# A change to a kernel

A Trainium2 kernel in Tile. Each change is traced through the code before it is run; then its result is given, and at the end why.

## The inputs

The reference program's inputs, by name, type and shape:

~~~text
x: float32 [2708, 512]
adj: float32 [2708, 2708]
L0_gnn_W: float32 [512, 512]
L0_gnn_b: float32 [512]
L2_gnn_W_sa: float32 [512, 512]
L2_gnn_a_sa: float32 [1, 1024]
L2_gnn_W_gcnb: float32 [512, 512]
L2_gnn_b_gcnb: float32 [512]
L2_gnn_Wa: float32 [1, 1024]
L2_gnn_ba: float32 [1]
L2_gnn_Wb: float32 [1, 1024]
L2_gnn_bb: float32 [1]
L3_gnn_weight: float32 [512, 512]
~~~

## The kernel

This version passes the check below. Parts that the changes do not touch are left out, as marked.

~~~python
from contextlib import ExitStack, contextmanager
import concourse.bass as bass
import concourse.tile as tile
from concourse import mybir
from concourse.masks import make_identity
from concourse._compat import with_exitstack
F32 = mybir.dt.float32
F32R = mybir.dt.float32r
BF16 = mybir.dt.bfloat16
F16 = mybir.dt.float16
I32 = mybir.dt.int32
AF = mybir.ActivationFunctionType
ALU = mybir.AluOpType
AX = mybir.AxisListType
PSUM = bass.MemoryType.PSUM
DRAM = bass.MemoryType.DRAM
P = 128
LN_EPS = 1e-5
HEAD_EPS = 1e-12
SUM_EPS = 1e-5
SLOPE = 0.01
MASKED = 1e30
WHOLE128 = 1.5 * 2.0**30
ROOM = (0, 9, 8, 7, 7, 6, 6, 6, 5, 5, 5, 5, 5, 4, 4, 4, 4, 4, 4, 4, 4, 1)
DIRECT = {1: (0, 1), 2: (0,), 3: (0,), 5: (0,), 8: (0,), 9: (0,),
          13: (0,), 14: (0,), 15: (0,), 16: (0,), 17: (0,)}
GROUPS = (
    (1,), (2, 3), (4, 5, 6), (7, 8, 9), (10, 11, 12), (13, 14, 15), (16, 17, 18), (19, 20), (21,),
)
WHOLE3 = 5
AHEAD3 = 5
FETCHES3 = 3
def over_partitions(row: bass.AP, n: int):
    return bass.AP(tensor=row.tensor, offset=row.offset, ap=[[0, P], [1, n]])
@with_exitstack
def dense_layers(
    ctx: ExitStack,
    tc: tile.TileContext,
    x: bass.AP,
    adj: bass.AP,
    adj_t: bass.AP,
    w0_t: bass.AP,
    b0: bass.AP,
    w_sa: bass.AP,
    a_sa: bass.AP,
    w_gcnb: bass.AP,
    b_gcnb: bass.AP,
    wa: bass.AP,
    ba: bass.AP,
    wb: bass.AP,
    bb: bass.AP,
    w3_t: bass.AP,
    out: bass.AP,
):
    nc = tc.nc
    N, D = x.shape
    KC = D // P
    NB = -(-N // P)
    W = 2 * P
    NG = -(-N // W)
    CH = 3
    NFULL = N // P
    AHEAD = 6
    PREP = 2
    def rows(b: int) -> int:
        return min(P, N - b * P)
    def width(g: int) -> int:
        return min(W, N - g * W)
    def blocks(g: int):
        return [b for b in (2 * g, 2 * g + 1) if b < NB]
    parts = [(j, min(CH, NFULL - j), P) for j in range(0, NFULL, CH)]
    if N % P:
        parts.append((NFULL, 1, N % P))
    NPART = len(parts)
    PER_LAYER = NG * NPART
    const = ctx.enter_context(tc.tile_pool(name="const", bufs=1))
    feat = ctx.enter_context(tc.tile_pool(name="feat", bufs=1))
    fa_ctx = ctx.enter_context(ExitStack())
    stream = ctx.enter_context(tc.tile_pool(name="stream", bufs=AHEAD + 1))
    work = ctx.enter_context(tc.tile_pool(name="work", bufs=2))
    small = ctx.enter_context(tc.tile_pool(name="small", bufs=4))
    ps_mm = ctx.enter_context(tc.tile_pool(name="ps_mm", bufs=6, space=PSUM))
    ps_sm = ctx.enter_context(tc.tile_pool(name="ps_sm", bufs=2, space=PSUM))
    fb = [feat.tile([P, D], F32, tag=f"fb{b}", name=f"fb{b}") for b in range(NB)]
    fc = [feat.tile([P, D], F32, tag=f"fc{b}", name=f"fc{b}") for b in range(NB)]
    fa_pool = fa_ctx.enter_context(tc.tile_pool(name="feat_a", bufs=1))
    fa = [fa_pool.tile([P, D], F32, tag=f"fa{b}", name=f"fa{b}") for b in range(NB)]
    ident = const.tile([P, P], F32, name="ident")
    make_identity(nc, ident)
    ident_b = const.tile([P, P], BF16, name="ident_b")
    nc.vector.tensor_copy(ident_b, ident)
    ones = const.tile([P, 1], F32, name="ones")
    nc.vector.memset(ones, 1.0)
    half = const.tile([P, NB], F32, name="half")
    nc.vector.memset(half, 0.5)
    neg_half = const.tile([P, 1], F32, name="neg_half")
    nc.vector.memset(neg_half, -0.5)
    b0_row = const.tile([P, D], F32, name="b0_row")
    nc.scalar.dma_start(b0_row, over_partitions(b0, D))
    bg_row = const.tile([P, D], F32, name="bg_row")
    nc.scalar.dma_start(bg_row, over_partitions(b_gcnb, D))
    ba_col = const.tile([P, 1], F32, name="ba_col")
    nc.scalar.dma_start(ba_col, over_partitions(ba, 1))
    bb_col = const.tile([P, 1], F32, name="bb_col")
    nc.scalar.dma_start(bb_col, over_partitions(bb, 1))
    row_sum = const.tile([P, NB], F32, name="row_sum")
    row_cnt = const.tile([P, NB], F32, name="row_cnt")
    dinv = const.tile([P, NB], F32, name="dinv")
    head = const.tile([P, NB], F32, name="head")
    rdeg = const.tile([P, NB], F32, name="rdeg")
    nc.vector.memset(row_sum, 1.0)
    nc.vector.memset(row_cnt, 1.0)
    cols = const.tile([P, NB, 6], F32, name="cols")
    nc.vector.memset(cols, 1.0)
    chunk_of = {}
    issued = [0]
    def load_until(k: int):
        while issued[0] <= min(k, 4 * PER_LAYER - 1):
            i = issued[0]
            g, part = divmod(i % PER_LAYER, NPART)
            j0, nj, r = parts[part]
            w = width(g)
            t = stream.tile([P, CH, W], F32, tag="adj", name=f"adj{i}")
            nc.sync.dma_start(
                t[:r, :nj, :w],
                adj_t[j0 * P : j0 * P + (nj - 1) * P + r, g * W : g * W + w].rearrange(
                    "(j p) i -> p j i", p=r
                ),
            )
            chunk_of[i] = t
            issued[0] += 1
    def run_layer(layer: int, products, prep, finish):
        base = layer * PER_LAYER
        ready = {}
        acc = {}
        for k in range(PER_LAYER):
            for q in range(k, min(k + PREP, PER_LAYER - 1) + 1):
                if q not in ready:
                    load_until(base + q + (AHEAD - PREP))
                    ready[q] = prep(*divmod(q, NPART), chunk_of.pop(base + q))
            g, part = divmod(k, NPART)
            operands = ready.pop(k)
            if part == 0:
                acc = {
                    b: [ps_mm.tile([P, D], F32, tag="mm", name=f"l{layer}_{n}_{b}") for n in products]
                    for b in blocks(g)
                }
            j0, nj, r = parts[part]
            for jj in range(nj):
                j = j0 + jj
                for ib, b in enumerate(blocks(g)):
                    m = rows(b)
                    for ps, terms in zip(acc[b], operands):
                        for n, (lhs, rhs) in enumerate(terms):
                            nc.tensor.matmul(
                                ps[:m, :],
                                lhs[:r, jj, ib * P : ib * P + m],
                                rhs[j][:r, :],
                                start=(j == 0 and n == 0),
                                stop=(j == NB - 1 and n == len(terms) - 1),
                            )
            if part == NPART - 1:
                for b in blocks(g):
                    finish(b, *acc[b])
    def transposed(pool, src, b: int, dt, eye, name: str):
        m = rows(b)
        ps = ps_sm.tile([P, KC, P], dt, tag="sm", name=f"{name}p{b}")
        for k in range(KC):
            nc.tensor.transpose(ps[:, k, :m], src[:m, k * P : (k + 1) * P], eye[:m, :m])
        t = pool.tile([P, KC, P], dt, tag=name, name=f"{name}{b}", bufs=2)
        nc.scalar.copy(t[:, :, :m], ps[:, :, :m])
        return t
    def project(xt, b: int, weight, name: str):
        m = rows(b)
        ps = ps_mm.tile([P, D], F32, tag="mm", name=f"{name}{b}")
        for k in range(KC):
            nc.tensor.matmul(
                ps[:m, :], xt[:, k, :m], weight[:, k, :], start=(k == 0), stop=(k == KC - 1)
            )
        return ps
    def as_row(dst, src, name: str):
        for b0_ in range(0, NB, KC):
            ps = ps_sm.tile([P, KC * P], F32, tag="sm", name=f"{name}{b0_}")
            n = 0
            for b in range(b0_, min(b0_ + KC, NB)):
                m = rows(b)
                nc.tensor.transpose(
                    ps[:, n : n + m], src(b)[:m].to_broadcast([m, P]), ident[:m, :m]
                )
                n += m
            nc.scalar.copy(dst[:, b0_ * P : b0_ * P + n], ps[:, :n])
    def layernorm(dst, t, m: int, name: str):
        st = small.tile([P, 6], F32, tag="st", name=f"st_{name}")
        nc.vector.bn_stats(st[:m], t[:m])
        mv = small.tile([P, 2], F32, tag="mv", name=f"mv_{name}")
        nc.vector.bn_aggr(mv[:m], st[:m])
        rs = small.tile([P, 1], F32, tag="rs", name=f"rs_{name}")
        nc.vector.tensor_scalar(rs[:m], mv[:m, 1:2], LN_EPS, None, op0=ALU.add)
        nc.gpsimd.tensor_tensor(rs[:m], rs[:m], neg_half[:m], op=ALU.pow)
        nc.vector.tensor_scalar(
            dst[:m], t[:m], mv[:m, 0:1], rs[:m], op0=ALU.subtract, op1=ALU.mult
        )
    def weights(dst, src):
        nc.scalar.dma_start(dst, src.rearrange("(k p) o -> p k o", p=P))
    with tc.tile_pool(name="pre0", bufs=1) as pre:
        w0 = pre.tile([P, KC, D], F32, name="w0")
        weights(w0, w0_t)
        for b in range(NB):
            m = rows(b)
            nc.scalar.dma_start(fb[b][:m], x[b * P : b * P + m, :])
            ar = pre.tile([P, N], F32, tag="arow", name=f"arow{b}", bufs=2)
            nc.sync.dma_start(ar[:m], adj[b * P : b * P + m, :])
            xt = transposed(pre, fb[b], b, F32, ident, "xt0_")
            ps = project(xt, b, w0, "y0_")
            nc.scalar.activation(ar[:m], ar[:m], AF.Copy, accum_out=row_sum[:m, b : b + 1])
            nc.vector.tensor_scalar(
                ar[:m], ar[:m], 0.0, 0.0, op0=ALU.is_gt, op1=ALU.add,
                accum_out=row_cnt[:m, b : b + 1],
            )
            dc = dinv[:m, b : b + 1]
            nc.vector.tensor_scalar(dc, row_sum[:m, b : b + 1], 1.0, None, op0=ALU.add)
            nc.gpsimd.tensor_tensor(dc, dc, neg_half[:m], op=ALU.pow)
            nc.vector.tensor_scalar(fc[b][:m], ps[:m], dc, None, op0=ALU.mult)
            nc.vector.tensor_tensor(fb[b][:m], fb[b][:m], b0_row[:m], op=ALU.add)
        nc.gpsimd.tensor_tensor(head, row_cnt, half, op=ALU.pow)
        nc.vector.tensor_scalar(head, head, HEAD_EPS, None, op0=ALU.max)
        nc.vector.reciprocal(head, head)
        nc.vector.tensor_tensor(rdeg, row_cnt, head, op=ALU.mult)
        nc.vector.tensor_tensor(rdeg, rdeg, row_sum, op=ALU.add)
        nc.vector.reciprocal(rdeg, rdeg)
    def finish0(b, ps):
        m = rows(b)
        t = work.tile([P, D], F32, tag="t", name=f"t0_{b}")
        nc.vector.tensor_tensor(t[:m], ps[:m], fc[b][:m], op=ALU.add)
        nc.vector.scalar_tensor_tensor(
            t[:m], t[:m], dinv[:m, b : b + 1], fb[b][:m], op0=ALU.mult, op1=ALU.add
        )
        layernorm(fa[b], t, m, f"0_{b}")
    run_layer(0, ["y"], lambda g, part, a: [[(a, fc)]], finish0)
    with tc.tile_pool(name="l1", bufs=1) as l1:
        head_row = l1.tile([P, N], F32, name="head_row")
        as_row(head_row, lambda b: head[:, b : b + 1], "head_")
        def prep1(g, part, a):
            j0, nj, r = parts[part]
            w = width(g)
            inc = l1.tile([P, CH, W], F32, tag="inc", name=f"inc{g}_{part}", bufs=PREP + 2)
            row = head_row[:r, None, g * W : g * W + w].to_broadcast([r, nj, w])
            av = a[:r, :nj, :w]
            nc.vector.scalar_tensor_tensor(
                inc[:r, :nj, :w], av, 0.0, row, op0=ALU.is_gt, op1=ALU.mult
            )
            nc.vector.tensor_tensor(inc[:r, :nj, :w], inc[:r, :nj, :w], av, op=ALU.add)
            return [[(inc, fa)]]
        def finish1(b, ps):
            m = rows(b)
            t = work.tile([P, D], F32, tag="t", name=f"t1_{b}")
            nc.vector.scalar_tensor_tensor(
                t[:m], ps[:m], rdeg[:m, b : b + 1], fa[b][:m], op0=ALU.mult, op1=ALU.add
            )
            layernorm(fb[b], t, m, f"1_{b}")
        run_layer(1, ["e"], prep1, finish1)
    with tc.tile_pool(name="l2", bufs=1) as l2:
        sl_row = l2.tile([P, N], F32, name="sl_row")
        with tc.tile_pool(name="pre2", bufs=1) as pre:
            wsa = pre.tile([P, KC, D], F32, name="wsa")
            weights(wsa, w_sa)
            wg = pre.tile([P, KC, D], F32, name="wg")
            weights(wg, w_gcnb)
            a_rows = pre.tile([P, 2 * D], F32, name="a_rows")
            nc.scalar.dma_start(a_rows, over_partitions(a_sa, 2 * D))
            vrows = pre.tile([4 * KC, P], F32, name="vrows")
            nc.scalar.dma_start(vrows[: 2 * KC], wa.rearrange("o (c q) -> (o c) q", q=P))
            nc.scalar.dma_start(vrows[2 * KC :], wb.rearrange("o (c q) -> (o c) q", q=P))
            vec = pre.tile([P, 6, KC], F32, name="vec")
            pv = ps_sm.tile([P, KC * P], F32, tag="sm", name="pv")
            nc.tensor.transpose(pv[:, : 4 * KC], vrows, ident[: 4 * KC, : 4 * KC])
            nc.vector.tensor_copy(vec[:, 0:4, :].rearrange("p t k -> p (t k)"), pv[:, : 4 * KC])
            for s in range(2):
                for k in range(KC):
                    scr = work.tile([P, D], F32, tag="t", name=f"scr{s}_{k}")
# ... lines 281 to 284 left out
            for b in range(NB):
# ... lines 286 to 289 left out
                pc = ps_sm.tile([P, KC * P], F32, tag="sm", name=f"pc{b}")
# ... lines 291 to 300 left out
        with tc.tile_pool(name="main2", bufs=2) as main:
            sums = {}
            def prep2(g, part, a):
# ... lines 304 to 306 left out
                if part == 0:
                    sums[g] = [
                        main.tile([P, W], F32, tag=f"sum_{n}", name=f"sum_{n}{g}") for n in "eab"
                    ]
                se, sa, sb = sums[g]
                z = main.tile([P, CH, W], F32, tag="z", name=f"z{g}_{part}", bufs=2)
# ... lines 313 to 319 left out
                e = main.tile([P, CH, W], F32, tag="e", name=f"e{g}_{part}", bufs=PREP + 2)
# ... lines 321 to 339 left out
            def finish2(b, p_b, p_a):
                m = rows(b)
                g, ib = divmod(b, 2)
                pc = ps_sm.tile([P, KC * P], F32, tag="sm", name=f"ps2_{b}")
# ... lines 344 to 347 left out
                att = small.tile([P, 4], F32, tag="att", name=f"att{b}")
# ... lines 349 to 355 left out
                t = work.tile([P, D], F32, tag="t", name=f"t2_{b}")
# ... lines 357 to 368 left out
    l3 = ctx.enter_context(tc.tile_pool(name="l3", bufs=1))
    xw = [l3.tile([P, D], F32R, tag=f"xw{b}", name=f"xw{b}") for b in range(NB)]
    with tc.tile_pool(name="pre3", bufs=1) as pre:
        bw = pre.tile([P, KC, D], BF16, name="bw")
        for k in range(KC):
            w3 = pre.tile([P, D], F32, tag="w3", name=f"w3_{k}")
            nc.scalar.dma_start(w3, w3_t[k * P : (k + 1) * P, :])
            neg = pre.tile([P, D], F32, tag="neg", name=f"neg{k}")
# ... lines 377 to 380 left out
        for b in range(NB):
            m = rows(b)
            bx = pre.tile([P, D], BF16, tag="bx", name=f"bx{b}", bufs=2)
# ... lines 384 to 387 left out
    def prep3(g, part, a):
        j0, nj, r = parts[part]
        w = width(g)
        av = a[:r, :nj, :w]
        hi = l3.tile([P, CH, W], F32R, tag="hi", name=f"hi{g}_{part}", bufs=PREP + 2)
        lo = l3.tile([P, CH, W], F32R, tag="lo", name=f"lo{g}_{part}", bufs=PREP + 2)
        nc.scalar.copy(hi[:r, :nj, :w], av)
        nc.vector.tensor_tensor(
            lo[:r, :nj, :w], av, hi[:r, :nj, :w].bitcast(F32), op=ALU.subtract
        )
        return [[(lo, xw), (hi, xw)]]
    def finish3(b, ps):
        m = rows(b)
        t = work.tile([P, D], F32, tag="t", name=f"t3_{b}")
        nc.vector.scalar_tensor_tensor(
            t[:m], ps[:m], 0.0, fb[b][:m], op0=ALU.max, op1=ALU.add
        )
        o = work.tile([P, D], F32, tag="o", name=f"o{b}")
        layernorm(o, t, m, f"3_{b}")
        nc.scalar.dma_start(out[b * P : b * P + m, :], o[:m])
    run_layer(3, ["o"], prep3, finish3)
@with_exitstack
def sparse_layers(ctx, tc, x, adj, adj_t, w0_t, b0, w_sa, a_sa, w_gcnb, b_gcnb, wa, ba, wb, bb, w3_t,
                  out, over):
    nc = tc.nc
    N, D = x.shape
    KC = D // P
    NB = -(-N // P)
    PAD = N
    FW = D + 4
    def rows(b: int) -> int:
        return min(P, N - b * P)
    def direct(b: int):
        return tuple(range(NB)) if b == 0 else DIRECT.get(b, ())
    def tiles(b: int) -> int:
        return len(direct(b)) + ROOM[b]
    const = ctx.enter_context(tc.tile_pool(name="s_const", bufs=1))
    feat = ctx.enter_context(tc.tile_pool(name="s_feat", bufs=1))
    small = ctx.enter_context(tc.tile_pool(name="s_small", bufs=4))
    dram = ctx.enter_context(tc.tile_pool(name="s_dram", bufs=1, space=DRAM))
    f = [feat.tile([P, FW], F32, tag=f"f{b}", name=f"f{b}") for b in range(NB)]
    f0_other = feat.tile([P, FW], F32, tag="f0_other", name="f0_other")
    first = [f[0], f0_other]
    packed = [feat.tile([P, NB, P], F32, tag="a0", name="a0")] + [
        feat.tile([P, tiles(b), rows(b)], F32, tag=f"a{b}", name=f"a{b}") for b in range(1, NB)
    ]
    index_of = {
        g[0]: const.tile([P, sum(ROOM[b] for b in g)], I32, tag=f"i{g[0]}", name=f"i{g[0]}")
# ... lines 436 to 441 left out
    y_rows = dram.tile([PAD + P, D], F32, tag="y_rows", name="y_rows")
    x1_rows = dram.tile([PAD + P, D], F32, tag="x1_rows", name="x1_rows")
    x2_rows = dram.tile([PAD + P, FW], F32, tag="x2_rows", name="x2_rows")
    xw_rows = dram.tile([PAD + P, D], F16, tag="xw_rows", name="xw_rows")
    ident = const.tile([P, P], F32, name="s_ident")
    make_identity(nc, ident)
    ones = const.tile([P, 1], F32, name="s_ones")
    nc.vector.memset(ones, 1.0)
    ones_b = const.tile([P, 1], BF16, name="s_ones_b")
    nc.vector.memset(ones_b, 1.0)
    neg_half = const.tile([P, 1], F32, name="s_neg_half")
    nc.vector.memset(neg_half, -0.5)
    row_sum = const.tile([P, NB], F32, name="s_row_sum")
    nc.vector.memset(row_sum, 1.0)
    dinv = const.tile([P, NB], F32, name="s_dinv")
    rdeg = const.tile([P, NB], F32, name="s_rdeg")
    found = const.tile([P, NB], F32, name="s_found")
    nc.vector.memset(found, 0.0)
    dia = const.tile([P, NB], F32, name="s_dia")
    dia_own = const.tile([P, NB], F32, name="s_dia_own")
    nc.vector.memset(dia_own, 0.0)
    dia_pos = const.tile([P, NB], F32, name="s_dia_pos")
    own0 = const.tile([P, NB], F32, name="s_own0")
    own1 = const.tile([P, NB], F32, name="s_own1")
    head0_row = const.tile([P, P], F32, name="s_head0_row")
    vl_row = const.tile([P, D], F32, name="s_vl_row")
    for t in (*f, f0_other):
        nc.vector.memset(t[:, D + 1 :], 0.0)
    def own_by_itself(b: int) -> bool:
        return b not in direct(b)
    def gathered(pool, dst_w: int, src, b: int, i: int, dtype=F32):
        t = pool.tile([P, FW if dst_w > D else D], dtype, tag="xg", name=f"xg{b}_{i}")
        nc.gpsimd.indirect_dma_start(
            out=t[:, :dst_w], out_offset=None, in_=src[:, :],
            in_offset=bass.IndirectOffsetOnAxis(ap=index[b][:, i : i + 1], axis=0),
        )
        return t
    @contextmanager
    def in_order():
# ... lines 481 to 485 left out
        for i in traced[start:]:
            if i.engine in ahead:
                tc.add_manual_dep(
# ... lines 489 to 495 left out
    def rsqrt_of(dst, v, m: int, n: int, name: str):
        r = small.tile([P, 2, 4], F32, tag="rsqs", name=f"rsqs_{name}")
        r0, r1 = r[:m, 0, :n], r[:m, 1, :n]
        nc.scalar.activation(r0, v, AF.Sqrt)
        newton(dst, v, r0, r1, n)
    def newton(dst, v, r0, r1, n: int):
        nc.vector.reciprocal(r0, r0)
        if n == 1:
            nc.vector.scalar_tensor_tensor(r1, r0, v, r0, op0=ALU.mult, op1=ALU.mult)
        else:
            nc.vector.tensor_tensor(r1, r0, v, op=ALU.mult)
            nc.vector.tensor_tensor(r1, r1, r0, op=ALU.mult)
        nc.vector.tensor_scalar(r1, r1, -0.5, 1.5, op0=ALU.mult, op1=ALU.add)
        nc.vector.tensor_tensor(dst, r0, r1, op=ALU.mult)
    def layernorm(dst, t, m: int, name: str, on_pool: bool = False, on_act: bool = False):
        st = small.tile([P, 6], F32, tag="st", name=f"st_{name}")
        nc.vector.bn_stats(st[:m], t[:m])
        mv = small.tile([P, 2], F32, tag="mv", name=f"mv_{name}")
        nc.vector.bn_aggr(mv[:m], st[:m])
        rs = small.tile([P, 2], F32, tag="rs", name=f"rs_{name}")
# ... lines 516 to 531 left out
    ps_mm = l01_ps.enter_context(tc.tile_pool(name="s_ps_mm", bufs=2, reuse_waits="tile", space=PSUM))
    l0_ps = ctx.enter_context(ExitStack())
    ps_t = l0_ps.enter_context(
        tc.tile_pool(name="s_ps_t", bufs=1, side="right", reuse_waits="tile", space=PSUM)
    )
    ps_s = l0_ps.enter_context(
        tc.tile_pool(name="s_ps_s", bufs=1, side="right", reuse_waits="tile", space=PSUM)
    )
    l01 = ctx.enter_context(ExitStack())
    heads = l01.enter_context(tc.tile_pool(name="s_heads", bufs=1, reuse_waits="tile"))
    head_row = heads.tile([P, N], F32, name="s_head_row")
    with tc.tile_pool(name="s_pre", bufs=1) as pre:
        TM = max(ROOM)
        TS = max(sum(ROOM[b] for b in g) for g in GROUPS)
        GM = max(len(g) for g in GROUPS)
        NT = NB + 3
        CUT = (NB // 2) * P
        arows = {}
        row_sums = pre.tile([P, NB, 2], F32, name="s_row_sums")
        def place_of_x(b: int):
            return f[b] if b else first[1]
        def load(b: int):
            m = rows(b)
            arows[b] = []
            for c0, c1 in ((0, CUT), (CUT, N)):
                ar = pre.tile([P, CUT], F32, tag="arow", name=f"arow{b}_{c0}", bufs=4)
                nc.sync.dma_start(ar[:m, : c1 - c0], adj[b * P : b * P + m, c0:c1])
                arows[b].append(ar[:m, : c1 - c0])
        def load_x(b: int):
            m = rows(b)
            nc.sync.dma_start(place_of_x(b)[:m, :D], x[b * P : b * P + m, :])
            nc.sync.dma_start(packed[0][:m, b, :], adj_t[b * P : b * P + m, 0:P])
# ... lines 564 to 567 left out
        w0 = pre.tile([P, KC, D], F32, name="s_w0")
        nc.scalar.dma_start(w0, w0_t.rearrange("(k p) o -> p k o", p=P))
        zero = pre.tile([P, D], F32, tag="y", name="s_zero", bufs=3)[:, :P]
# ... lines 571 to 577 left out
        masked = pre.tile([P, FW - D], F32, name="s_masked")
# ... lines 579 to 582 left out
        tri = pre.tile([P, P], F32, name="s_tri")
# ... lines 584 to 588 left out
        step = pre.tile([P, P], BF16, name="s_step")
# ... lines 590 to 593 left out
        off_dia = pre.tile([P, P], BF16, name="s_off_dia")
        nc.vector.tensor_scalar(off_dia, ident, 0.0, None, op0=ALU.is_equal)
        slot = pre.tile([P, TM * P], mybir.dt.int16, name="s_slot")
        nc.gpsimd.iota(slot, pattern=[[1, TM * P]], base=0, channel_multiplier=0)
        turn_i = pre.tile([P, TM], I32, name="s_turn_i")
        nc.gpsimd.iota(turn_i, pattern=[[P, TM]], base=1, channel_multiplier=1)
        order = pre.tile([P, TM], F32, name="s_order")
        nc.vector.tensor_copy(order, turn_i)
        start_i = pre.tile([P, NB], I32, name="s_start_i")
        nc.gpsimd.iota(start_i, pattern=[[P, NB]], base=-PAD, channel_multiplier=0)
        start = pre.tile([P, NB], F32, name="s_start")
        nc.vector.tensor_copy(start, start_i)
        lane_i = pre.tile([P, GM], I32, name="s_lane_i")
        nc.gpsimd.iota(lane_i, pattern=[[0, GM]], base=0, channel_multiplier=1)
        lane = pre.tile([P, GM], BF16, name="s_lane")
        nc.vector.tensor_copy(lane, lane_i)
        keep = pre.tile([P, GM, NB], BF16, name="s_keep")
        nc.vector.memset(keep, 1.0)
        nc.vector.memset(keep[:, :, 0:1], 0.0)
        def sum_rows(b: int):
            m = rows(b)
            for h, ar in enumerate(arows[b]):
                unused = pre.tile([P, CUT], mybir.dt.uint8, tag="unused", name=f"unused{b}_{h}", bufs=1)
                nc.scalar.activation(
                    unused[:m, : ar.shape[1]], ar, AF.Copy, accum_out=row_sums[:m, b, h : h + 1]
                )
        def degree(b: int):
            m = rows(b)
            deg = small.tile([P, 1], F32, tag="deg", name=f"deg{b}")
            nc.vector.scalar_tensor_tensor(
                deg[:m], row_sums[:m, b, 0:1], 1.0, row_sums[:m, b, 1:2], op0=ALU.add, op1=ALU.add
            )
            degree_of[b] = deg
        degree_of = {}
        def root(b: int):
            m = rows(b)
            deg = degree_of[b]
            root_ = small.tile([P, 2], F32, tag="root", name=f"root{b}")
            nc.scalar.activation(root_[:m, 0:1], deg[:m], AF.Sqrt)
            degree_of[b] = (deg, root_)
        def inverse_root(b: int):
            m = rows(b)
            deg, root_ = degree_of.pop(b)
            newton(dinv[:m, b : b + 1], deg[:m], root_[:m, 0:1], root_[:m, 1:2], 1)
        search = {}
        group_of = {b: g for g in GROUPS for b in g}
        def mark(b: int):
# ... lines 641 to 643 left out
            if i == 0:
                find = ps_s.tile([P, D], F32, tag="find", name=f"find{b}", bufs=2)
# ... lines 646 to 651 left out
            mask = pre.tile([P, NB * P], BF16, tag="mask", name=f"mask{b}", bufs=2)
            nc.vector.memset(mask[:, N:], 0.0)
            for ar, c0 in zip(arows[b], (0, CUT)):
# ... lines 655 to 658 left out
                if own_by_itself(b) and 0 <= own < ar.shape[1]:
# ... lines 660 to 663 left out
                    scr = small.tile([P, P], F32, tag="dia", name=f"dia{b}", bufs=1)
# ... lines 665 to 675 left out
        def own_diagonal(b: int):
            if own_by_itself(b):
                g, m = group_of[b], rows(b)
                nc.vector.scalar_tensor_tensor(
                    dia_own[:m, b : b + 1], search[g]["hits"][:m, g.index(b), b : b + 1], 0.0,
                    dia[:m, b : b + 1], op0=ALU.is_equal, op1=ALU.mult,
                )
        def count(g):
            b0_, G = g[0], len(g)
            hit = small.tile([P, GM, NB], BF16, tag="hit", name=f"hit{b0_}")
            nc.vector.tensor_scalar(hit[:, :G], search[g]["hits"], 0.0, None, op0=ALU.is_gt)
            turn = small.tile([P, GM, NB], F32, tag="turn", name=f"turn{b0_}")
# ... lines 688 to 693 left out
            table = small.tile([P, GM, NT], BF16, tag="table", name=f"table{b0_}")
# ... lines 695 to 697 left out
        def count_partitions(g):
            b0_, G = g[0], len(g)
            nc.tensor.matmul(
                search[g]["before"], tri, found[:, b0_ : b0_ + G], start=True, stop=True
            )
        def steps_of(g):
            b0_, G = g[0], len(g)
            table, diff = search[g]["table"], search[g]["diff"]
            base = small.tile([P, 2, GM], F32, tag="base", name=f"base{b0_}")
            nc.vector.tensor_copy(base[:, 0, :G], search[g]["before"])
# ... lines 708 to 718 left out
        def look_up(g):
            b0_, G = g[0], len(g)
            base, diff = search[g]["base"], search[g]["diff"]
            steps = small.tile([P, GM, NT], BF16, tag="steps", name=f"steps{b0_}")
            nc.scalar.copy(steps[:, :G], diff.rearrange("p (g c) -> p g c", g=G))
            looked = ps_s.tile([P, D], F32, tag="looked", name=f"looked{b0_}", bufs=1)
            T = sum(ROOM[b] for b in g)
            lv = looked[:, : T * NT].rearrange("p (t c) -> p t c", t=T)
            after = pre.tile([P, TS * P], BF16, tag="after", name=f"after{b0_}", bufs=1)
# ... lines 728 to 740 left out
        def keep_looked(g):
            T = sum(ROOM[b] for b in g)
            look = pre.tile([P, TS, NT], F32, tag="look", name=f"look{g[0]}", bufs=2)
            nc.scalar.copy(look[:, :T], search[g]["looked"])
            search[g]["look"] = look
        def list_nodes(g):
            b0_ = g[0]
            T = sum(ROOM[b] for b in g)
            look = search.pop(g)["look"]
            own = small.tile([P, TS], F32, tag="turns", name=f"turns{b0_}")
# ... lines 751 to 770 left out
            row_at = small.tile([P, TS], I32, tag="row_at", name=f"row_at{b0_}")
# ... lines 772 to 785 left out
        def fetch(n: int):
            for b, t, row in to_fetch[:n]:
                nc.gpsimd.indirect_dma_start(
                    out=packed[b][:, t + len(direct(b)), :], out_offset=None, in_=adj_t,
                    in_offset=bass.IndirectOffsetOnAxis(ap=row, axis=0), element_offset=b * P,
                )
            del to_fetch[:n]
        sum0 = ps_mm.tile([P, D], F32, tag="sum0", name="l0_0", bufs=1)
        summed = []
        x_t, y_of = {}, {}
        def transpose_x(b: int):
            m = rows(b)
            xr = place_of_x(b)
            pt = ps_t.tile([P, KC, P], F32, tag="t", name=f"pt0_{b}")
            for k in range(KC):
                nc.tensor.transpose(pt[:, k, :m], xr[:m, k * P : (k + 1) * P], ident[:m, :m])
            x_t[b] = pt
        def keep_transposed(b: int):
            m = rows(b)
            pt = x_t[b]
            xt = pre.tile([P, KC, P], F32, tag="xt", name=f"xt0_{b}", bufs=2)
            nc.scalar.copy(xt[:, :, :m], pt[:, :, :m])
            x_t[b] = xt
        def project0(b: int):
            m = rows(b)
            xt = x_t.pop(b)
            ps = ps_mm.tile([P, D], F32, tag="mm", name=f"y{b}")
            for k in range(KC):
                nc.tensor.matmul(
                    ps[:m], xt[:, k, :m], w0[:, k, :], start=(k == 0), stop=(k == KC - 1)
                )
            y_of[b] = ps
        def scale0(b: int):
            m = rows(b)
            ps = y_of[b]
            y = f[0] if b == 0 else pre.tile([P, D], F32, tag="y", name=f"yt{b}", bufs=3)
            nc.scalar.activation(y[:m, :D], ps[:m], AF.Copy, scale=dinv[:m, b : b + 1])
            nc.scalar.dma_start(y_rows[b * P : b * P + m, :], y[:m, :D])
            y_of[b] = y
        def fold(b: int):
            m = rows(b)
            y, xr = y_of[b], place_of_x(b)
            nc.vector.scalar_tensor_tensor(
                own0[:m, b : b + 1], dia_own[:m, b : b + 1], 1.0, dinv[:m, b : b + 1],
                op0=ALU.add, op1=ALU.mult,
            )
            nc.vector.tensor_tensor(xr[:m, :D], xr[:m, :D], b0_row[:m], op=ALU.add)
            nc.vector.scalar_tensor_tensor(
                xr[:m, :D], y[:m, :D], own0[:m, b : b + 1], xr[:m, :D], op0=ALU.mult, op1=ALU.add
            )
        def grow0(b: int):
            y, m = y_of.pop(b), rows(b)
            nc.tensor.matmul(
                sum0, packed[0][:m, b, :], y[:m, :D], start=(not summed),
                stop=(len(summed) == NB - 1),
            )
            summed.append(b)
        def add_row_sums(g):
            b0_, n, m = g[0], len(g), rows(g[0])
            nc.vector.tensor_tensor(
                row_sum[:m, b0_ : b0_ + n], row_sums[:m, b0_ : b0_ + n, 0],
                row_sums[:m, b0_ : b0_ + n, 1], op=ALU.add,
            )
        counts_of = {}
        def count_positive(g, pool):
            b0_, G, m = g[0], len(g), rows(g[0])
            hr = ps_s.tile([P, D], F32, tag="find", name=f"hr{b0_}", bufs=2)
# ... lines 853 to 858 left out
            for k, b in enumerate(g):
                n, nd = tiles(b), len(direct(b))
                valid = small.tile([P, TM], BF16, tag="valid", name=f"valid{b}")
                nc.vector.tensor_scalar(valid[:, : ROOM[b]], index[b], PAD, None, op0=ALU.is_lt)
                pos = pool.tile([P, max(ROOM) + 2, P], BF16, tag="pos", name=f"pos{b}", bufs=1)
# ... lines 864 to 870 left out
        def head_steps(g):
            b0_, G, m = g[0], len(g), rows(g[0])
            at = slice(b0_, b0_ + G)
            hd = small.tile([P, 3, GM], F32, tag="hd", name=f"hd{b0_}")
            h0, h1, cv = (hd[:m, c, :G] for c in range(3))
            r = small.tile([P, 2, GM], F32, tag="root", name=f"root_h{b0_}")
            r0, r1 = r[:m, 0, :G], r[:m, 1, :G]
            def counts():
                add_row_sums(g)
                if g == (0,):
                    nc.vector.tensor_tensor(cv, counts0[:, 0:1], counts0[:, 1:2], op=ALU.add)
                else:
                    nc.vector.tensor_tensor(
                        cv, counts_of[g][:m, D - GM : D - GM + G], dia_pos[:m, at], op=ALU.add
                    )
                nc.vector.tensor_scalar(h1, cv, HEAD_EPS**2, None, op0=ALU.max)
            def roots():
                nc.scalar.activation(r0, h1, AF.Sqrt)
            def shares():
                newton(h0, h1, r0, r1, G)
                nc.vector.tensor_tensor(h1, cv, h0, op=ALU.mult)
                nc.vector.tensor_tensor(h1, h1, row_sum[:m, at], op=ALU.add)
                nc.vector.reciprocal(rdeg[:m, at], h1)
                if g == (0,):
                    counts_of[g] = ps_s.tile([P, D], F32, tag="find", name="hr0", bufs=2)
                    return
                nc.vector.tensor_tensor(own1[:m, at], h0, dia_pos[:m, at], op=ALU.mult)
                nc.vector.tensor_tensor(own1[:m, at], own1[:m, at], dia_own[:m, at], op=ALU.add)
                nc.vector.tensor_tensor(own1[:m, at], own1[:m, at], rdeg[:m, at], op=ALU.mult)
                nc.vector.tensor_scalar(own1[:m, at], own1[:m, at], 1.0, None, op0=ALU.add)
            def spread():
                hr = counts_of[g]
                for k in range(G):
                    nc.tensor.transpose(
                        hr[:, k * m : (k + 1) * m], hd[:m, 0, k : k + 1].to_broadcast([m, P]),
                        ident[:m, :m],
                    )
            def keep_heads():
                hr = counts_of.pop(g)
                dst = head0_row if g == (0,) else head_row[:, b0_ * P : b0_ * P + G * m]
                nc.scalar.copy(dst, hr[:, : G * m])
            return [counts, roots, shares, spread, keep_heads]
        counts0 = small.tile([P, 2], F32, tag="counts", name="counts0", bufs=1)
        def count_block0():
            for h, ar in enumerate(arows.pop(0)):
                nc.vector.tensor_scalar(
                    ar, ar, 0.0, 0.0, op0=ALU.is_gt, op1=ALU.add, accum_out=counts0[:, h : h + 1]
                )
        last_at = {g: arrival.index(g[-1]) for g in GROUPS}
        NTURN = len(arrival)
        def came(at: int):
            return arrival[at] if 0 <= at < NTURN else None
        def each(action, at: int):
            if 0 <= at < NTURN:
                action(arrival[at])
        def turn(at: int):
            step_of = {at - last_at[g]: g for g in GROUPS}
            def chain(action, since: int):
                if since in step_of:
                    action(step_of[since])
# ... lines 931 to 957 left out
        room = pre.tile([1, NB], F32, name="s_room")
        for b in range(NB):
            nc.vector.memset(room[:, b : b + 1], float(P * ROOM[b]))
        tot = ps_s.tile([P, D], F32, tag="find", name="tot", bufs=2)
        nc.tensor.matmul(tot[0:1, :NB], ones, found, start=True, stop=True)
        n_over = pre.tile([1, 1], F32, name="s_n_over")
# ... lines 964 to 966 left out
    work = ctx.enter_context(tc.tile_pool(name="s_work", bufs=2, side="right", reuse_waits="tile"))
    w2 = ctx.enter_context(ExitStack())
    wp = w2.enter_context(tc.tile_pool(name="s_w2", bufs=1, side="right", reuse_waits="tile"))
    wsa = wp.tile([P, KC, D], F32, name="s_wsa")
    bw = wp.tile([P, KC, D], BF16, name="s_bw")
    vr_row = wp.tile([P, D], F32, name="s_vr_row")
    sequence = [0, 1, NB - 1, *range(2, NB - 1)]
    def features(b: int, i: int, old0):
        j = direct(b)[i]
        return f[j] if j else old0
    sum1 = ps_mm.tile([P, D], F32, tag="sum1", name="l1_0", bufs=1)
    with tc.tile_pool(name="s_l0", bufs=10, reuse_waits="tile") as lp:
        a_row = lp.tile([P, 2, D], F32, tag="a_row", name="s_a_row", bufs=1)
        vec = lp.tile([P, 2, KC], F32, tag="vec", name="s_vec", bufs=1)
        def attention_loads():
            nc.scalar.dma_start(wsa, w_sa.rearrange("(k p) o -> p k o", p=P))
            for s in range(2):
                nc.scalar.dma_start(
                    a_row[:, s, :], over_partitions(a_sa[0, s * D : (s + 1) * D], D)
                )
        def attention_columns(s: int):
            for k in range(KC):
                scr = lp.tile([P, D], F32, tag="scr", name=f"scr{s}_{k}", bufs=1)
                nc.vector.scalar_tensor_tensor(
                    scr, wsa[:, k, :], 1.0, a_row[:, s, :], op0=ALU.mult, op1=ALU.mult,
                    accum_out=vec[:, s, k : k + 1],
                )
        def attention_rows():
            for s, row in enumerate((vl_row, vr_row)):
                pv = ps_t.tile([P, KC, P], F32, tag="t", name=f"pv{s}")
                for k in range(KC):
                    nc.tensor.transpose(
                        pv[:, k, :], vec[:, s, k : k + 1].to_broadcast([P, P]), ident
                    )
                nc.scalar.copy(row.rearrange("p (k i) -> p k i", i=P), pv)
        def signs(k: int):
            w3 = work.tile([P, D], F32, tag="xb", name=f"s_w3_{k}")
            nc.scalar.dma_start(w3, w3_t[k * P : (k + 1) * P, :])
            neg = lp.tile([P, D], F32, tag="scr", name=f"s_neg{k}", bufs=1)
            nc.vector.tensor_scalar(neg, w3, 0.0, None, op0=ALU.is_lt)
            nc.vector.scalar_tensor_tensor(
                bw[:, k, :], w3, 0.0, neg, op0=ALU.is_gt, op1=ALU.subtract
            )
        nc.vector.memset(own1[:, 0:1], 1.0)
        grown1 = []
        def grow1(j: int):
            r = rows(j)
            inc = lp.tile([P, P], F32, tag="inc0", name=f"inc0_{j}", bufs=2)
# ... lines 1015 to 1030 left out
        def several(*actions):
            def act():
                for a in actions:
                    a()
            return act
# ... lines 1036 to 1045 left out
        for at, b in enumerate(sequence):
            m = rows(b)
            if b:
# ... lines 1049 to 1052 left out
                for i, j in enumerate(direct(b)):
                    if j == b:
                        own = lp.tile([P, D], F32, tag="own", name=f"y_own{b}", bufs=1)
# ... lines 1056 to 1060 left out
                ps = ps_mm.tile([P, D], F32, tag="mm", name=f"l0_{b}")
# ... lines 1062 to 1070 left out
            t = work.tile([P, D], F32, tag="t", name=f"t0_{b}")
# ... lines 1072 to 1082 left out
    wp2 = w2.enter_context(tc.tile_pool(name="s_w22", bufs=1, side="right", reuse_waits="tile"))
    vrows = wp2.tile([2 * KC, P], F32, name="s_vrows")
    nc.scalar.dma_start(vrows[:KC], wa[0, :D].rearrange("(c q) -> c q", q=P))
    nc.scalar.dma_start(vrows[KC:], wb[0, :D].rearrange("(c q) -> c q", q=P))
    bab = wp2.tile([P, 2], F32, name="s_bab")
    nc.scalar.dma_start(bab[:, 0:1], over_partitions(ba, 1))
    nc.scalar.dma_start(bab[:, 1:2], over_partitions(bb, 1))
    own_row = wp2.tile([P, 2, D], F32, name="s_own_row")
    nc.scalar.dma_start(own_row[:, 0, :], over_partitions(wa[0, D:], D))
    nc.scalar.dma_start(own_row[:, 1, :], over_partitions(wb[0, D:], D))
    bg_row = wp2.tile([P, D], F32, name="s_bg_row")
    nc.scalar.dma_start(bg_row, over_partitions(b_gcnb, D))
    wg = wp2.tile([P, KC, D], F32, name="s_wg")
    nc.scalar.dma_start(wg, w_gcnb.rearrange("(k p) o -> p k o", p=P))
    wab = wp2.tile([P, 2, KC], F32, name="s_wab")
    l2_ps = ctx.enter_context(ExitStack())
    ps_acc = l2_ps.enter_context(
        tc.tile_pool(name="s_ps_acc", bufs=2, side="right", reuse_waits="tile", space=PSUM)
    )
    state = {}
    def old_new(b: int):
        return (f[b], f[b]) if b else (first[0], first[1])
    def open_block(b: int, pool, ps_pool, tag: str):
        m = rows(b)
        old, _ = old_new(b)
        own = small.tile([P, 5], F32, tag="own", name=f"own{b}")
        for c, row in enumerate((vl_row, own_row[:, 0, :], own_row[:, 1, :])):
            scr = work.tile([P, D], F32, tag="xb", name=f"scr2_{b}_{c}")
# ... lines 1111 to 1115 left out
        slp = ps_pool.tile([P, KC * P], F32, tag=tag, name=f"slp{b}")
        nc.tensor.transpose(slp[:, :m], own[:m, 0:1].to_broadcast([m, P]), ident[:m, :m])
        sl = pool.tile([P, P], F32, tag="sl", name=f"sl{b}")
        nc.vector.tensor_copy(sl[:, :m], slp[:, :m])
        esum = pool.tile([P, P], F32, tag="esum", name=f"esum{b}")
        state[b] = {"own": own, "sl": sl, "esum": esum, "src": {}, "ae": {}, "parts": []}
    def weights_of(ev, av, sl, a, scores, name: str):
        n = len(scores)
        for i, score in enumerate(scores):
            nc.scalar.activation(ev[:, i, :], sl, AF.Identity, bias=score)
        nc.vector.scalar_tensor_tensor(ev, ev, SLOPE, ev, op0=ALU.mult, op1=ALU.max)
        nc.vector.tensor_scalar(av, a, 0.0, MASKED, op0=ALU.is_equal, op1=ALU.mult)
        nc.vector.tensor_tensor(ev, ev, av, op=ALU.add)
        nc.scalar.activation(ev, ev, AF.Exp, scale=-1.0)
    def add_products(b: int, src, ae, r: int, is_first: bool, is_last: bool):
        m = rows(b)
        acc = state[b]["acc"]
        for k in range(KC):
            nc.tensor.matmul(
                acc[:, k, :].rearrange("p (h i) -> p h i", h=2)[:, :, :m],
                src[:r, k * P : (k + 1) * P], ae[:r, :, :m],
                start=(is_first and k % 2 == 0), stop=(is_last and k % 2 == 1),
            )
    def finish1(b: int, ps):
        m = rows(b)
        old, new = (f[b], f[b]) if b else (first[1], first[0])
        t = work.tile([P, D], F32, tag="t", name=f"t1_{b}")
# ... lines 1143 to 1152 left out
    with tc.tile_pool(name="s_l1", bufs=8, reuse_waits="tile") as lp:
        pv = ps_mm.tile([P, D], F32, tag="mm", name="pv2")
        nc.tensor.transpose(pv[:, : 2 * KC], vrows, ident[: 2 * KC, : 2 * KC])
        nc.vector.tensor_copy(wab.rearrange("p t k -> p (t k)"), pv[:, : 2 * KC])
        def grow2(j: int, n: int):
            r = rows(j)
            st = state[0]
            ae = lp.tile([P, 2, P], F32, tag="ae0", name=f"ae0_{j}", bufs=2)
# ... lines 1161 to 1172 left out
        for at, b in enumerate(sequence):
            m = rows(b)
            if b:
# ... lines 1176 to 1178 left out
                ps = ps_mm.tile([P, D], F32, tag="mm", name=f"l1_{b}")
                for i0 in range(0, len(src), 4):
                    n = min(4, len(src) - i0)
                    a = packed[b][:, i0 : i0 + n, :]
                    inc = lp.tile([P, 4, P], F32, tag="inc", name=f"inc{b}_{i0}", bufs=3)
# ... lines 1184 to 1197 left out
            if at == 1:
                open_block(0, wp2, ps_mm, "mm")
                state[0]["acc"] = ps_acc.tile([P, KC, 2 * P], F32, tag="acc", name="acc0")
# ... lines 1201 to 1204 left out
    xw0 = feat.tile([P, D], F32R, tag="xw0", name="xw0")
    with tc.tile_pool(name="s_l2o", bufs=1, reuse_waits="tile") as op, \
            tc.tile_pool(name="s_l2", bufs=2, reuse_waits="tile") as lp, \
            tc.tile_pool(name="s_ps_pr", bufs=2, reuse_waits="tile", space=PSUM) as ps_pr, \
            tc.tile_pool(name="s_ps_s2", bufs=2, reuse_waits="tile", space=PSUM) as ps_s2:
        ident_b = op.tile([P, P], BF16, name="s_ident_b")
        nc.vector.tensor_copy(ident_b, ident)
        CH = 3
        def parts_of_sums(b: int):
            runs = [(i, min(CH, tiles(b) - i)) for i in range(0, tiles(b), CH)]
            return ([None] if own_by_itself(b) else []) + runs
        def prepare(b: int, c: int):
# ... lines 1217 to 1220 left out
            if run is None:
                own = st["own"]
                ae = lp.tile([P, 2, P], F32, tag="aeo", name=f"aeo{b}", bufs=2)
# ... lines 1224 to 1249 left out
            ae = lp.tile([P, CH, 2, P], F32, tag="ae", name=f"ae{b}_{i0}", bufs=3)
# ... lines 1251 to 1263 left out
            else:
                part = lp.tile([P, P], F32, tag="part", name=f"part{b}_{i0}")
# ... lines 1266 to 1270 left out
        def gathered_2(b: int, t: int):
            g = lp.tile([P, FW], F32, tag="xg", name=f"xg2_{b}_{t}", bufs=7)
            nc.gpsimd.indirect_dma_start(
                out=g, out_offset=None, in_=x2_rows[:, :],
                in_offset=bass.IndirectOffsetOnAxis(ap=index[b][:, t : t + 1], axis=0),
            )
            return g
        def accumulate(b: int, c: int):
            m = rows(b)
            st = state[b]
            if c == 0:
                st["acc"] = ps_acc.tile([P, KC, 2 * P], F32, tag="acc", name=f"acc{b}")
# ... lines 1283 to 1292 left out
        def project2(b: int):
# ... lines 1294 to 1296 left out
            pt = op.tile([P, KC, 2, P], F32, tag="pt", name=f"pt2_{b}", bufs=1)
# ... lines 1298 to 1302 left out
            pc = ps_s2.tile([P, KC * P], F32, tag="sm", name=f"pc{b}")
# ... lines 1304 to 1308 left out
            ph = ps_pr.tile([P, D], F32, tag="pr", name=f"ph{b}")
            pg = ps_pr.tile([P, D], F32, tag="pr", name=f"pg{b}")
# ... lines 1311 to 1316 left out
        def finish2(b: int):
# ... lines 1318 to 1321 left out
            att = small.tile([P, 4], F32, tag="att", name=f"att{b}")
# ... lines 1323 to 1330 left out
            t = work.tile([P, D], F32, tag="t", name=f"t2_{b}")
# ... lines 1332 to 1343 left out
            bx = op.tile([P, D], BF16, tag="bx", name=f"bx{b}", bufs=2)
            nc.vector.tensor_scalar(bx[:m], new[:m, :D], 0.0, None, op0=ALU.is_gt)
            st["bx"] = bx
        def sign_product(b: int):
            m = rows(b)
            bx = state.pop(b)["bx"]
            tb = ps_s2.tile([P, KC, P], BF16, tag="sm", name=f"tb{b}")
            for k in range(KC):
                nc.tensor.transpose(tb[:, k, :m], bx[:m, k * P : (k + 1) * P], ident_b[:m, :m])
            xt = op.tile([P, KC, P], BF16, tag="xt3", name=f"xt3_{b}", bufs=2)
            nc.scalar.copy(xt[:, :, :m], tb[:, :, :m])
            px = ps_pr.tile([P, D], F32, tag="pr", name=f"px{b}")
# ... lines 1356 to 1361 left out
            xw = op.tile([P, D], F16, tag="xw", name=f"xw{b}", bufs=2)
# ... lines 1363 to 1365 left out
        def open_and_list(b: int):
            open_block(b, lp, ps_s2, "sm")
            state[b]["parts"] = parts_of_sums(b)
# ... lines 1369 to 1371 left out
        for at, b in enumerate(order2):
# ... lines 1373 to 1396 left out
    with tc.tile_pool(name="s_l3", bufs=11, reuse_waits="tile") as lp, \
            tc.tile_pool(name="s_ps_w", bufs=1, reuse_waits="tile", space=PSUM) as ps_w, \
            tc.tile_pool(name="s_ps_3", bufs=3, reuse_waits="tile", space=PSUM) as ps_3:
        W3 = WHOLE3 * P
        CH3 = 4
        PW = max(CH3 * P, W3)
        def halves_of(a, r: int, w: int, name: str):
            p = lp.tile([P, 2, PW], F32R, tag="parts", name=f"p{name}", bufs=4)
            low, high = p[:r, 0, :w], p[:r, 1, :w]
            nc.scalar.copy(high, a)
            nc.vector.tensor_tensor(low, a, high.bitcast(F32), op=ALU.subtract)
            return p
        turn = [0]
        def widened(t, r: int, name: str):
            g = lp.tile([P, D], F32R, tag="wide", name=f"w{name}", bufs=4)
            turn[0] += 1
            if turn[0] % 3 == 0:
                nc.vector.tensor_copy(g[:r], t[:r])
            else:
                nc.scalar.copy(g[:r], t[:r])
            return g
        moments = []
        def finish3(b: int, ps, more: bool):
# ... lines 1420 to 1422 left out
            t = work.tile([P, D], F32, tag=("t", "xb")[k], name=f"t3_{b}")
# ... lines 1424 to 1426 left out
            st = small.tile([P, 6], F32, tag="st", name=f"st_3_{b}")
            nc.vector.bn_stats(st[:m], t[:m])
            mv = moments[0][2] if k else small.tile([P, 2, 2], F32, tag="mv3", name=f"mv_3_{b}")
# ... lines 1430 to 1434 left out
            rs = small.tile([P, 2, 2], F32, tag="rs3", name=f"rs_3_{b}")
# ... lines 1436 to 1449 left out
        def gather3(b: int):
            sources3[b] = [gathered(lp, D, xw_rows, b, t, F32R) for t in range(ROOM[b])]
        order3 = [NB - 1, *range(WHOLE3, NB - 1)]
        gather3(order3[0])
        gather3(order3[1])
        whole = [ps_w.tile([P, D], F32, tag=f"w{b}", name=f"l3_{b}") for b in range(WHOLE3)]
        def whole_tile(j: int):
            r = rows(j)
            if j:
                g = lp.tile([P, D], F16, tag="xs", name=f"xs{j}", bufs=4)
# ... lines 1460 to 1463 left out
            a = lp.tile([P, W3], F32, tag="aw", name=f"aw{j}", bufs=4)
            nc.sync.dma_start(a[:r], adj_t[j * P : j * P + r, :W3])
            p = halves_of(a[:r], r, W3, f"w{j}")
            for b in range(WHOLE3):
                for h in range(2):
                    nc.tensor.matmul(
# ... lines 1470 to 1472 left out
        j = 0
        while j < AHEAD3:
            whole_tile(j)
            j += 1
        due = 0
        for at, b in enumerate(order3):
            m = rows(b)
            xo = lp.tile([P, D], F16, tag="xo", name=f"xo{b}", bufs=3)
# ... lines 1481 to 1485 left out
            ps = ps_3.tile([P, D], F32, tag="mm", name=f"l3_{b}")
            dp = lp.tile([P, 2, P], F32R, tag="dp", name=f"dp{b}", bufs=2)
# ... lines 1488 to 1512 left out
            if j == NB and whole and len(moments) == 1:
                finish3(WHOLE3 - len(whole), whole.pop(0), False)
            due += ROOM[b]
            while j < NB and due >= FETCHES3:
                whole_tile(j)
                j += 1
                due -= FETCHES3
@with_exitstack
def kernel_body(
# ... lines 1522 to 1538 left out
):
    nc = tc.nc
    args = (x, adj, adj_t, w0_t, b0, w_sa, a_sa, w_gcnb, b_gcnb, wa, ba, wb, bb, w3_t, out)
    flag = ctx.enter_context(tc.tile_pool(name="flag", bufs=1))
    over = flag.tile([1, 1], I32, name="over")
# ... lines 1544 to 1550 left out
):
# ... lines 1552 to 1572 left out
    for name, a in given.items():
        a = np.ascontiguousarray(a)
        arrays[f"in_{name}_dram"] = a
        args.append(
            nc.dram_tensor(
# ... lines 1578 to 1580 left out
    args.append(nc.dram_tensor("out_dram", x.shape, F32, kind="ExternalOutput").ap())
# ... lines 1582 to 1586 left out
~~~

## The check

Each version is built for the chip and then run in the instruction-level simulator with its race detector on. The run must end, and the outputs must be finite and agree with the reference within bounds. A version can fail by a data race, a semaphore race, a deadlock, NaN or inf, wrong values, a read of memory that it has not written, or a refusal by the build. The simulator fills memory that was never written with NaN and refuses most reads of bytes that still belong to an earlier tile. Tile gives a tile its slot at its first write; tiles of one tag take their slots in the order in which the code first writes them, while other ready work may be reordered; a deadlock over slots is found when the kernel is built.

## Change 1, to the kernel above

~~~diff
--- before.py
+++ after.py
@@ -28,8 +28,8 @@
     (1,), (2, 3), (4, 5, 6), (7, 8, 9), (10, 11, 12), (13, 14, 15), (16, 17, 18), (19, 20), (21,),
 )
 WHOLE3 = 5
-AHEAD3 = 5
-FETCHES3 = 3
+AHEAD3 = 3
+FETCHES3 = 3.5
 def over_partitions(row: bass.AP, n: int):
     return bass.AP(tensor=row.tensor, offset=row.offset, ap=[[0, P], [1, n]])
 @with_exitstack
~~~

### Trace

1. The diff has one hunk. `AHEAD3 = 5` becomes `AHEAD3 = 3`, and `FETCHES3 = 3` becomes `FETCHES3 = 3.5`. Both are read only in the last part of `sparse_layers`: `while j < AHEAD3`, `due >= FETCHES3` and `due -= FETCHES3`. They decide when `whole_tile(j)` is traced, so they touch tags "xs", "aw", "parts" and "wide" of `s_l3`, the PSUM tiles `whole[0..4]` of `s_ps_w`, and the moment of `if j == NB and whole and len(moments) == 1`.

2. Is a float legal where `FETCHES3` is used? `due = 0`, then `due += ROOM[b]`, then a comparison and a subtraction. The value never enters a shape, slice or name; `j` stays an integer through `j += 1`. Multiples of 3.5 are exact in binary. No operand changes.

3. NB is `-(-N // P)` for N = 2708 and P = 128; ROOM has 22 entries with blocks 0 to 21, and GROUPS ends at 21. So NB = 22. `order3 = [NB - 1, *range(WHOLE3, NB - 1)]` is 21, 5, 6, ..., 20, which is 17 trips. ROOM over the order: 21:1, 5:6, 6:6, 7:6, 8:5, 9:5, 10:5, 11:5, 12:5, 13:4, 14:4, 15:4, 16:4, 17:4, 18:4, 19:4, 20:4. The cumulative values are 1, 7, 13, 19, 24, 29, 34, 39, 44, 48, 52, 56, 60, 64, 68, 72, 76.

4. Do all 22 tiles get traced? Before: 5 ahead, 17 to go, at 3 each 51 is needed, reached at b=14 (cumulative 52, trip index 10). Index 11 to 16 leave six trips in which `j == NB` holds at the check.
After: 3 ahead, 19 to go, at 3.5 each 66.5 is needed. Floor of cumulative/3.5 by trip: 0, 2, 3, 5, 6, 8, 9, 11, 12, 13, 14, 16, 17, 18, 19, 20, 21. The value 19 is first met at cumulative 68, trip index 14 (b=18), since 64/3.5 = 18.3. So j becomes 22 at the end of trip 14; the contractions of `whole` are complete in the trace.

5. Does every `whole` tile still get finished? The line `if j == NB and whole and len(moments) == 1: finish3(WHOLE3 - len(whole), whole.pop(0), False)` stands before the `while` of its trip. With j = 22 at the end of trip 14, only trips 15 and 16 (b=19, 20) can meet it. Each trip pops at most one. There are five tiles. Before, six trips were available. After, at most two of the five are popped here.

6. Is there a later drain of the remaining tiles? The text after the loop's `while` runs `j += 1`, `due -= FETCHES3`, then directly `@with_exitstack` and `def kernel_body(`. No lines are marked as left out between. So no drain follows the loop. Lines 1488 to 1512 inside the loop are left out, though, and could hold another pop or a call of `finish3` for `whole`, for example on the last trip.

7. What do the printed lines say about that possibility? `finish3(b, ps, more)` pairs blocks: `k` selects ("t","xb"), and `moments[0][2] if k` shares the mv tile. `len(moments) == 1` means one block waits for its partner, and `False` for `more` closes the pair or the series. With 17 ordered blocks and five whole ones, 22 blocks are needed. If each trip calls `finish3` for its own b with a condition such as "a whole is coming", five trips pair a whole with an ordered block and 12 remaining pair among themselves. The pairing depends on hidden code; the `more` argument may depend on `j` or on the last trip. Before, the available six trips with pairing leave moments at 1 only on some: if a whole follows each b, trips 11 to 15 would do five and trip 16 would be alone.

8. If a whole block is never finished, `out` rows of that block in 0..4 are never written. In simulator memory those rows hold NaN, and the output is not finite. Rows of three 128-row blocks would be affected in that case.

9. The slots of the later tracing: "aw", "xs" and "parts" have 4 bufs, "aw" and "parts" released by the matmuls right after. `gathered(...)` tags "xg" have 11 bufs; largest two blocks hold 12 with ROOM 6, but gathers precede unchanged. Fewer tiles ahead reduce demand. `whole[b]` gets its first write at j=0, before the loop still; PSUM stays 5 + 3 = 8 banks. No slot cycle arises.

10. Weighing: the float and slots close. The open count is two trips for five whole tiles with no drain after the loop. Unless the hidden lines drain, at least three blocks of `out` stay unwritten on every schedule. The forecast is NaN in the output.

Verdict before the run: it produces NaN or inf (chance of passing: 7 in 100).

### Result

The version produced NaN or inf.

~~~text
output 0 (2708, 512): relative error nan (under 2e-2 is asked for); farthest at (128, 0): nan for -0.6184443235397339; 262144 of 1386496 elements are not finite
~~~

## Trying a fix

Step 5 found this fault: the message's 262144 / 512 = 512 rows, starting at row 128, are blocks 1 to 4. Only block 0 was popped, likely because trip 16 left `moments` empty. The repair has to finish what remains in `whole` after the loop.

~~~diff
--- before.py
+++ after.py
@@ -1518,4 +1518,6 @@
                 j += 1
                 due -= FETCHES3
+        while whole:
+            finish3(WHOLE3 - len(whole), whole.pop(0), bool(whole) and not moments)
 @with_exitstack
 def kernel_body(
~~~

With `j` at 22 after trip 14, all products of `whole` are traced before the drain. Arguments are evaluated from left to right, so blocks 1 to 4 are numbered before each pop and form the pairs (1, 2) and (3, 4), with `more` true and then false. The drain stays inside the pools and adds no tag. The risk is the hidden part of `finish3`: how it treats `more` and empties `moments`. The single popped block fits this reading. Chance of passing: 90 in 100.

The patched version passed the check.

The run confirms that draining `whole` after the loop cures the fault with both constants of the change kept; the patched version was not run on a chip. The reading of `more` and of the emptying of `moments` was a guess at left-out lines, which the pass bears out without showing those lines. The patch gives up the interleaving of these blocks: `finish3` of blocks 1 to 4 is now traced after the loop over the ordered blocks.

## Why change 1 failed

The rule comes from the code: the trips left once `j` reaches NB must supply a pop for every tile of `whole`, or a drain must follow the loop. As blocks finish in pairs, only every second trip opens a pair until the first pop; from then on each pop closes its trip's pair, so every later trip but the last opens a new one. By this pairing, trips 11 to 15 popped all five before the change. A chip would be harmed too: the unstored output rows would hold whatever was there before (not run).

The trace in hindsight. The forecast was right. Steps 4 and 5 decided it: `j` reaches 22 at the end of trip 14, leaving two trips for five tiles.

Step 7 is right at "trips 11 to 15 would do five and trip 16 would be alone". With pairing, trip 11 is the 12th block and opens a pair, so trips 11 to 15 do the five.

Steps 6 and 7 rested on left-out lines of the loop and of `finish3`. The result settles the first doubt: no hidden drain saved the tiles. One popped tile fits the pairing, and so does the pass of the patched version, which finishes the other four as two pairs. Step 8's "Rows of three 128-row blocks" is false: four blocks were left unwritten. Step 10's "at least three" held. Step 9's "gathers precede unchanged" was a guess, and no such failure was reported. Its "released by the matmuls right after" is false for "aw": the printed readers of that tile are the copy and the subtraction in `halves_of`, and the matmuls take the tile of tag "parts" that it returns.

To carry over. When a constant that paces prefetching changes, and finishing work is triggered only after the prefetch ends, count the loop trips left against the items still to finish, including any pairing condition, and look for a drain after the loop.
